# A change to a kernel

A Trainium2 kernel in Tile for eight cores. Each change is traced through the code before it is run; then its result is given, and at the end why.

## The inputs

From the reference program:

~~~python
kernel_name = 'mk_macaron_d1_jaxref_r8_6863ba'
~~~

The reference program's inputs, by name, type and shape, before any split over the cores:

~~~text
L0_attn_x: bfloat16 [8, 512, 128]
L0_attn_Wq: bfloat16 [128, 1024]
L0_attn_bq: bfloat16 [1024]
L0_attn_Wk: bfloat16 [128, 64]
L0_attn_bk: bfloat16 [64]
L0_attn_Wv: bfloat16 [128, 64]
L0_attn_bv: bfloat16 [64]
L0_attn_Wo: bfloat16 [1024, 128]
L0_attn_bo: bfloat16 [128]
L0_ffn_gate_w: bfloat16 [128, 8]
L0_ffn_gate_b: bfloat16 [8]
L0_ffn_w1: bfloat16 [8, 128, 128]
L0_ffn_b1: bfloat16 [8, 128]
L0_ffn_w2: bfloat16 [8, 128, 128]
L0_ffn_b2: bfloat16 [8, 128]
L0_ffn_w3: bfloat16 [8, 128, 128]
L0_ffn_b3: bfloat16 [8, 128]
~~~

## The kernel

This version passes the check below.

~~~python
from concourse import bass, mybir
ACT = mybir.ActivationFunctionType
ALU = mybir.AluOpType
AX = mybir.AxisListType
ENG = mybir.EngineType
F32 = mybir.dt.float32
BF = mybir.dt.bfloat16
F16 = mybir.dt.float16
ALL = [list(range(8))]
def input_shard_spec():
    return {"L0_attn_x": (("core_a", "core_b", "hbm"), None, None)}
def kernel(tc, ins, outs):
    nc = tc.nc
    out = outs[0]
    I = ins
    with tc.sbuf_pool(name="const", bufs=1) as cst, tc.sbuf_pool(name="work", bufs=1) as wk, tc.sbuf_pool(name="rot", bufs=2) as rot:
        ve = {n: cst.tile([128 if n == "a" else 64, 128], BF, name=f"ve{n}") for n in "ac"}
        xall = cst.tile([128, 8, 512], BF, name="xall")
        iall = cst.tile([64, 8, 512], BF, name="iall")
        nc.scalar.preload_act_table_set("natural_log_exp_and_others")
        with tc.collective(replica_groups=ALL, shared_outs=[ve["a"][:], ve["c"][:], xall[:], iall[:]], sems=4) as cc, \
                tc.manual_schedule(engines={ENG.PE, ENG.Activation, ENG.DVE, ENG.Pool}):
            body(tc, nc, I, out, cst, wk, rot, cc, ve, xall, iall)
def body(tc, nc, I, out, cst, wk, rot, cc, ve, xall, iall):
    sem = dict(zip("acxi", cc.sems))
    x = cst.tile([128, 4, 128], BF, name="x")
    nc.sync.dma_start(x[:], I["L0_attn_x"].rearrange("b (p j) d -> p (b j) d", j=4))
    rows = cst.tile([128, 128], BF, name="rows")
    nc.vector.memset(rows[:], 0.0)
    w1 = cst.tile([128, 8, 128], BF, name="w1")
    w2 = cst.tile([128, 8, 128], BF, name="w2")
    w3 = cst.tile([128, 8, 128], BF, name="w3")
    gw = cst.tile([128, 8], BF, name="gw")
    nb3 = cst.tile([128, 8, 128], BF, name="nb3")
    bvp = cst.tile([128, 64], BF, name="bvp")
    bop = cst.tile([128, 128], BF, name="bop")
    wk2 = cst.tile([128, 2, 64], BF, name="wk2")
    wv = cst.tile([128, 64], BF, name="wv")
    wq = cst.tile([128, 1024], BF, name="wq")
    wo = cst.tile([128, 8, 128], BF, name="wo")
    nc.sync.dma_start(rows[0:8, :], I["L0_ffn_b1"][:, :])
    nc.sync.dma_start(rows[8:16, :], I["L0_ffn_b2"][:, :])
    nc.sync.dma_start(w1[:], I["L0_ffn_w1"].rearrange("e d o -> d e o"))
    nc.sync.dma_start(rows[16:24, :], I["L0_attn_bq"].rearrange("(r c) -> r c", c=128))
    nc.sync.dma_start(rows[24:32, :], I["L0_ffn_b3"][:, :])
    nc.sync.dma_start(gw[:], I["L0_ffn_gate_w"][:, :])
    nc.sync.dma_start(w2[:], I["L0_ffn_w2"].rearrange("e d o -> d e o"))
    nc.sync.dma_start(nb3[:].rearrange("p e o -> p (e o)"), I["L0_ffn_b3"].rearrange("(a e) o -> a (e o)", a=1).to_broadcast([128, 1024]))
    nc.sync.dma_start(w3[:], I["L0_ffn_w3"].rearrange("e d o -> d e o"))
    nc.sync.dma_start(wk2[:, 0, :], I["L0_attn_Wk"][:, :])
    nc.sync.dma_start(wk2[:, 1, :], I["L0_attn_Wk"][:, :])
    nc.sync.dma_start(wv[:], I["L0_attn_Wv"][:, :])
    nc.sync.dma_start(wq[:], I["L0_attn_Wq"][:, :])
    nc.sync.dma_start(wo[:], I["L0_attn_Wo"].rearrange("(c p) o -> p c o", p=128))
    warm = cst.tile([128, 512], BF, name="warm")
    nc.vector.memset(warm[:], 0.0)
    eps = cst.tile([128, 1], F32, name="eps")
    nc.vector.memset(eps[:], 1e-5)
    mhalf = cst.tile([128, 1], F32, name="mhalf")
    nc.gpsimd.memset(mhalf[:], -0.5)
    onec = cst.tile([128, 1], BF, name="onec")
    nc.vector.memset(onec[:], 1.0)
    id32 = cst.tile([128, 128], F32, name="id32")
    nc.gpsimd.memset(id32[:], 1.0)
    nc.gpsimd.affine_select(out=id32[:], in_=id32[:], compare_op=ALU.is_equal, fill=0.0, base=0, pattern=[[-1, 128]], channel_multiplier=1)
    row0 = cst.tile([128, 128], BF, name="row0")
    nc.gpsimd.memset(row0[:], 0.0)
    nc.gpsimd.memset(row0[0:1, :], 1.0)
    nc.gpsimd.memset(bvp[:], 0.0)
    nc.gpsimd.memset(bop[:], 0.0)
    nc.sync.dma_start(bvp[0:1, :], I["L0_attn_bv"].rearrange("(a e) -> a e", a=1))
    nc.sync.dma_start(bop[0:1, :], I["L0_attn_bo"].rearrange("(a e) -> a e", a=1))
    id16 = cst.tile([128, 128], F16, name="id16")
    nc.vector.tensor_copy(id16[:], id32[:])
    idb = cst.tile([128, 128], BF, name="idb")
    nc.vector.tensor_copy(idb[:], id32[:])
    kT = wk.tile([128, 512], F16, name="kT")
    va = wk.tile([128, 4, 65], F16, name="va")
    nc.vector.memset(va[:, :, 64:65], 1.0)
    biasT = cst.tile([128, 32], F32, name="biasT")
    one32 = cst.tile([128, 128], F32, name="one32")
    nc.gpsimd.memset(one32[:], 1.0)
    two32 = cst.tile([128, 128], F32, name="two32")
    nc.gpsimd.memset(two32[:], 2.0)
    b3m = cst.tile([128, 2, 8], F32, name="b3m")
    nc.gpsimd.memset(b3m[:], 0.0)
    class LN:
        def __init__(s, nm):
            s.st = wk.tile([128, 4, 6], F32, name=f"st{nm}")
            s.mv = wk.tile([128, 4, 2], F32, name=f"mv{nm}")
            s.rs = wk.tile([128, 4], F32, name=f"rstd{nm}")
            s.nm = wk.tile([128, 4], F32, name=f"nmean{nm}")
        def bst(s, src, j):
            nc.vector.bn_stats(s.st[:, j, :], src)
        def bag(s, j):
            nc.vector.bn_aggr(s.mv[:, j, :], s.st[:, j, :])
        def stats(s, src, j):
            s.bst(src, j)
            s.bag(j)
        def rstd(s, lo, hi):
            js = slice(lo, hi)
            nc.scalar.activation(s.rs[:, js], s.mv[:, js, 1], ACT.Ln, bias=eps[:])
            nc.scalar.activation(s.rs[:, js], s.rs[:, js], ACT.Exp, scale=-0.5)
        def rstd_pool(s, lo, hi):
            nc.vector.tensor_scalar(s.rs[:, lo:hi], s.mv[:, lo:hi, 1], 1e-5, None, ALU.add)
            nc.gpsimd.tensor_tensor(s.rs[:, lo:hi], s.rs[:, lo:hi], mhalf[:].to_broadcast([128, hi - lo]), ALU.pow)
        def negm(s, lo, hi, eng=nc.vector):
            eng.tensor_scalar(s.nm[:, lo:hi], s.mv[:, lo:hi, 0], -1.0, None, ALU.mult)
        def norm(s, dst, src, j):
            nc.vector.tensor_scalar(dst, src, s.mv[:, j, 0:1], s.rs[:, j:j + 1], ALU.subtract, ALU.mult)
        def norm_pool(s, dst, src, j):
            nc.gpsimd.tensor_scalar(dst, src, s.nm[:, j:j + 1], s.rs[:, j:j + 1], ALU.add, ALU.mult)
    xn = wk.tile([128, 4, 128], F32, name="xn")
    hi = wk.tile([128, 4, 128], F16, name="hi")
    lo = wk.tile([128, 4, 128], F16, name="lo")
    hT = wk.tile([128, 512], F16, name="hT")
    lT = wk.tile([128, 512], F16, name="lT")
    h1 = wk.tile([128, 8, 512], BF, name="h1")
    h2 = wk.tile([128, 8, 512], BF, name="h2")
    y = wk.tile([128, 8, 512], BF, name="y")
    iTs = {n: wk.tile([128 if n == "a" else 64, 512], BF, name=f"iT{n}") for n in "ac"}
    def dummies(t, k, n=512):
        for _ in range(k):
            nc.tensor.matmul(t[:, 0:n], warm[:, 0:128], warm[:, 0:n], start=True, stop=True)
    def ffn(nm, pa, pb):
        iT = iTs[nm]
        R = 16 if nm == "a" else 8
        vp = pa.tile([128, 8], F32, name="vp")
        G = {}
        shifted = set(range(8))
        def layer12(e, layer, eng):
            ps = pb.tile([128, 512], F32, name="psa" if eng == "a" else "psd", bufs=3 if eng == "a" else 2)
            w, s_, dst = (w1, None, h1) if layer == 0 else (w2, h1, h2)
            nc.tensor.matmul(ps[:], w[:, e, :], hT[:] if layer == 0 else s_[:, e, :], start=True, stop=True)
            b = biasT[:, layer * 8 + e:layer * 8 + e + 1]
            if eng == "a":
                nc.scalar.activation(dst[:, e, :], ps[:], ACT.Relu, bias=b)
            else:
                nc.vector.tensor_scalar(dst[:, e, :], ps[:], b, 0.0, ALU.add, ALU.max)
        def c7bias(e=7):
            ps = pb.tile([128, 4, 128], F32, name="psa", bufs=3)
            nc.tensor.matmul(ps[:], idb[:, 24 + e:25 + e].to_broadcast([128, 128]), rows[:].unsqueeze(1).to_broadcast([128, 4, 128]), start=True, stop=True)
            return ps
        def layer3(e, eng="v", ps=None):
            if eng == "a":
                ps = c7bias(e) if ps is None else ps
                for j in range(4):
                    nc.tensor.matmul(ps[:, j, :], h2[:, e, j * 128:(j + 1) * 128], w3[:, e, :], start=False, stop=True, skip_group_check=True)
                nc.scalar.activation(y[:, e, :].rearrange("p (j o) -> p j o", j=4), ps[:], ACT.Relu)
                shifted.discard(e)
                return
            ps = pb.tile([128, 4, 128], F32, name="psd", bufs=2)
            for j in range(4):
                nc.tensor.matmul(ps[:, j, :], h2[:, e, j * 128:(j + 1) * 128], w3[:, e, :], start=True, stop=True)
            nc.vector.scalar_tensor_tensor(y[:, e, :].rearrange("p (j o) -> p j o", j=4), nb3[:, e, :].unsqueeze(1).to_broadcast([128, 4, 128]), -1.0, ps[:], ALU.mult, ALU.max)
        def vmm(e):
            for j in range(4):
                nc.tensor.matmul(vp[:, e:e + 1], y[:, e, j * 128:(j + 1) * 128], G["wh"][:, j, e:e + 1], start=(e == 0 and j == 0), stop=True, skip_group_check=True)
        def gate1():
            nc.gpsimd.tensor_tensor(lo[:], xn[:], hi[:], ALU.subtract)
        def gate2(cp=nc.vector.tensor_copy):
            tp2 = pa.tile([128, 512], F16, name="tp")
            for j in range(4):
                nc.tensor.transpose(tp2[:, j * 128:(j + 1) * 128], lo[:, j, :], id16[:])
            cp(lT[:], tp2[:])
        def logits():
            pt = pa.tile([128, 4, 8], F32, name="lg")
            for j in range(4):
                nc.tensor.matmul(pt[:, j, :], hT[:, j * 128:(j + 1) * 128], gw[:], start=j == 0, stop=True, skip_group_check=True)
            for j in range(4):
                nc.tensor.matmul(pt[:, j, :], lT[:, j * 128:(j + 1) * 128], gw[:], start=False, stop=True, skip_group_check=True)
            mx = wk.tile([128, 8], F32, name="mx")
            nc.vector.tensor_reduce(mx[:], pt[:].rearrange("p j e -> p e j"), axis=AX.X, op=ALU.max)
            G["pt"], G["mx"] = pt, mx
        def gmax():
            mt = pa.tile([8, 128], F32, name="tp")
            nc.tensor.transpose(mt[:], G["mx"][:], id32[:])
            nmx = wk.tile([8, 1], F32, name="nmx")
            nc.vector.tensor_reduce(nmx[:], mt[:], axis=AX.X, op=ALU.max, negate=True)
            dg = wk.tile([8, 8], F32, name="dg")
            nc.vector.tensor_scalar(dg[:], id32[0:8, 0:8], nmx[:], None, ALU.mult)
            G["dg"] = dg
        def gexp():
            pt = G["pt"]
            nc.tensor.matmul(pt[:], one32[0:8, :], G["dg"][:].unsqueeze(1).to_broadcast([8, 4, 8]), start=False, stop=True, skip_group_check=True)
            pu = wk.tile([128, 4, 8], F32, name="pu")
            nc.scalar.activation(pu[:], pt[:], ACT.Exp)
            G["pu"] = pu
        def gsum0():
            pj = wk.tile([128, 8], F32, name="pj")
            nc.vector.tensor_reduce(pj[:], G["pu"][:].rearrange("p j e -> p e j"), axis=AX.X, op=ALU.add)
            G["pj"] = pj
        def gsum():
            sp = pa.tile([128, 8], F32, name="tp")
            nc.tensor.matmul(sp[:], two32[:], G["pj"][:], start=True, stop=True)
            rs = wk.tile([128, 8], F32, name="rsum")
            nc.vector.reciprocal(rs[:], sp[:])
            pe = wk.tile([128, 4, 8], F32, name="pe")
            nc.vector.tensor_tensor(pe[:], G["pu"][:], rs[:].unsqueeze(1).to_broadcast([128, 4, 8]), ALU.mult)
            G["pe"] = pe
        def gate4b():
            pe = G["pe"]
            t8 = wk.tile([128, 4, 8], F32, name="t8")
            for j in range(4):
                nc.vector.max(t8[:, j, :], pe[:, j, :])
            ind = wk.tile([128, 4, 8], BF, name="ind")
            nc.vector.tensor_tensor(ind[:], pe[:], t8[:, :, 1:2].to_broadcast([128, 4, 8]), ALU.is_ge)
            wh = wk.tile([128, 4, 8], BF, name="wh")
            indr = wk.tile([128, 4, R, 8], BF, name="indr")
            if nm == "a":
                nc.gpsimd.tensor_tensor(wh[:], pe[:], ind[:], ALU.mult)
                for j in range(4):
                    nc.gpsimd.tensor_copy(indr[:, j], ind[:, j, :].unsqueeze(1).to_broadcast([128, R, 8]))
            else:
                nc.gpsimd.tensor_copy(indr[:], ind[:].unsqueeze(2).to_broadcast([128, 4, R, 8]))
                nc.gpsimd.tensor_tensor(wh[:], pe[:], ind[:], ALU.mult)
            G["indr"], G["wh"] = indr, wh
        def gate5():
            ip = pa.tile([8 * R, 512], BF, name="tp")
            for j in range(4):
                nc.tensor.transpose(ip[:, j * 128:(j + 1) * 128], G["indr"][:, j].rearrange("p a b -> p (a b)"), idb[:])
            (nc.vector.tensor_copy if nm == "a" else nc.scalar.copy)(iT[:], ip[:])
            if nm == "c":
                cc.remote_dma_broadcast_einops(iall[:], iT[:], remote_sem=sem["i"], repeat="R p f -> S p R f")
        def wsum0():
            sw = pa.tile([128, 8], F32, name="lg")
            for j in range(4):
                nc.tensor.matmul(sw[:], onec[:].to_broadcast([128, 128]), G["wh"][:, j, :], start=j == 0, stop=j == 3)
            cr = wk.tile([128, 8], F32, name="cr")
            nc.vector.tensor_tensor(cr[:], sw[:], b3m[:, nm == "c"], ALU.mult)
            G["cr"] = cr
        def wsum():
            nc.tensor.matmul(vp[:], id32[:], G["cr"][:], start=False, stop=True, skip_group_check=True)
        A, B, C = (lambda e, g="a": layer12(e, 0, g)), (lambda e, g="a": layer12(e, 1, g)), layer3
        if nm == "a":
            gate1()
            A(0), A(1, "v"), A(2), A(3, "v"), B(0)
            gate2()
            B(1), A(4)
            nc.gpsimd.tensor_copy(b3m[:, 0, 0:7], biasT[:, 24:31])
            nc.gpsimd.tensor_copy(b3m[:, 1, 0:6], biasT[:, 24:30])
            logits()
            B(2), C(0)
            gmax()
            A(5), C(1), B(3), C(2)
            gexp()
            A(6)
            gsum0()
            B(4), C(3)
            gsum()
            gate4b()
            A(7), B(5), C(4), B(6), B(7)
            C(5)
            cb = c7bias()
            vmm(0)
            wsum0()
            C(6)
            vmm(1)
            C(7, "a", cb)
            vmm(2), vmm(3), vmm(4), vmm(5)
            wsum()
            vmm(6), vmm(7)
            pd = pa.tile([128, 512], F32, name="lg")
            dummies(pd, 1)
            assert shifted == set(range(7))
        else:
            B(0), B(1)
            logits()
            gmax()
            B(2), C(0), B(3), C(1)
            gexp()
            B(4)
            gsum0()
            C(2), B(5)
            gsum()
            B(6)
            gate4b()
            C(3), B(7), C(4)
            C(6, "a")
            cb = c7bias()
            gate5()
            C(5)
            C(7, "a", cb)
            wsum0()
            vmm(0), vmm(1), vmm(2), vmm(3), vmm(4), vmm(6)
            vmm(5), vmm(7)
            dummies(pa.tile([128, 512], F32, name="lg"), 1)
            assert shifted == set(range(6))
        k = 16 if nm == "a" else 8
        vb = wk.tile([128, k], BF, name=f"vb{nm}")
        if nm == "c":
            nc.vector.tensor_tensor(vb[:], vp[:], G["cr"][:], ALU.add)
        else:
            nc.vector.tensor_copy(vb[:, 0:8], vp[:])
            nc.vector.tensor_tensor(vb[:, 8:16], vp[:], vb[:, 0:8], ALU.subtract)
        vt = pa.tile([k, 128], BF, name="tp")
        nc.tensor.transpose(vt[:], vb[:], idb[:])
        vh = wk.tile([k, 128], BF, name=f"vh{nm}")
        nc.vector.tensor_copy(vh[:], vt[:])
        i1 = cc.remote_dma_broadcast_einops(ve[nm][:], vh[:], remote_sem=sem[nm], repeat="R p f -> S (R p) f")
        if nm == "a":
            dummies(pd, 1, 448)
            gate5()
        return i1
    with tc.psum_pool(name="pa1", bufs=1, reuse_waits="tile") as pa, tc.psum_pool(name="pb1", bufs=4, reuse_waits="tile") as pb:
        wps = pa.tile([128, 512], F32, name="vp")
        dummies(wps, 9)
        bt = pa.tile([128, 32], BF, name="lg")
        L = LN("a")
        L.bst(x[:, 0, :], 0)
        L.bst(x[:, 1, :], 1)
        L.bag(0)
        L.bst(x[:, 2, :], 2)
        L.bag(1)
        L.rstd(0, 2)
        L.bst(x[:, 3, :], 3)
        L.bag(2)
        L.negm(0, 2, nc.gpsimd)
        L.bag(3)
        L.rstd(2, 4)
        L.negm(2, 4, nc.gpsimd)
        tps = [pb.tile([128, 256], F16, name="psa", bufs=3) for _ in range(2)]
        for j in range(4):
            L.norm(hi[:, j, :], x[:, j, :], j)
            L.norm_pool(xn[:, j, :], x[:, j, :], j)
            nc.tensor.transpose(tps[j // 2][:, (j % 2) * 128:(j % 2) * 128 + 128], hi[:, j, :], id16[:])
            if j == 1:
                nc.scalar.copy(hT[:, 0:256], tps[0][:])
        nc.tensor.transpose(bt[:], rows[0:32, :], idb[0:32, 0:32])
        nc.vector.tensor_copy(hT[:, 256:512], tps[1][:])
        nc.vector.tensor_copy(biasT[:], bt[:])
        dummies(wps, 2)
        inc_a = ffn("a", pa, pb)
    LC = LN("c")
    x1 = wk.tile([128, 4, 128], F32, name="x1")
    x2 = wk.tile([128, 4, 128], F32, name="x2")
    with tc.psum_pool(name="pav", bufs=1, reuse_waits="tile") as pav, tc.psum_pool(name="psc", bufs=3, reuse_waits="tile") as psc, \
            tc.psum_pool(name="pm", bufs=1, reuse_waits="tile") as pm:
        acc = [pm.tile([128, 128], F32, name="m")[:]]
        accr = pav.tile([128, 3, 128], F32, name="av")
        acc += [accr[:, j, :] for j in range(3)]
        nc.tensor.matmul(acc[0], idb[:], x[:, 0, :], start=True, stop=True)
        for _ in range(3):
            nc.tensor.matmul(accr[:], idb[:], x[:, 1:4, :], start=True, stop=True)
        kps = psc.tile([128, 2, 512], F32, name="sc")[:, 0]
        dma_ = psc.tile([128, 2, 512], F32, name="sc")
        dm = psc.tile([128, 2, 512], F32, name="sc")
        cc.wait_inc(sem["a"], inc_a, acquire=[ve["a"][:]])
        for j in range(4):
            nc.tensor.matmul(acc[j], iTs["a"][:, j * 128:(j + 1) * 128], ve["a"][:], start=False, stop=True, skip_group_check=True)
        L = LN("b")
        xa = wk.tile([128, 4, 128], F16, name="xa")
        xaT = wk.tile([128, 512], F16, name="xaT")
        steps = [(j, g) for j in range(4) for g in range(2)]
        n = len(steps)
        rcall = wk.tile([128, 16, 4], F32, name="rcall")
        qTs, wts, avs, ons, oTs = {}, {}, {}, {}, {}
        def qproj(i):
            j, g = steps[i]
            qp = pm.tile([128, 4, 128], F32, name="m")
            for u in range(4):
                pr = g * 4 + u
                nc.tensor.matmul(qp[:, u, :], wq[:, pr * 128:(pr + 1) * 128], xaT[:, j * 128:(j + 1) * 128], start=True, stop=True)
            qT = rot.tile([128, 4, 128], F16, name="qT")
            nc.vector.tensor_tensor(qT[:], qp[:], biasT[:, 16 + g * 4:20 + g * 4].unsqueeze(2).to_broadcast([128, 4, 128]), ALU.add)
            qTs[i] = [qT]
        def qproj0(qb):
            nc.tensor.matmul(qb, rows[:], idb[:, 18:20].unsqueeze(2).to_broadcast([128, 2, 128]), start=True, stop=True)
            yield
            qps = (pm.tile([128, 2, 128], F32, name="m")[:], qb)
            for u in range(4):
                nc.tensor.matmul(qps[u // 2][:, u % 2, :], wq[:, u * 128:(u + 1) * 128], xaT[:, 0:128], start=u < 2, stop=True, skip_group_check=True)
            qTs[0] = [wk.tile([128, 2, 128], F16, name=f"qT0{h}") for h in range(2)]
            nc.vector.tensor_tensor(qTs[0][0][:], qps[0], biasT[:, 16:18].unsqueeze(2).to_broadcast([128, 2, 128]), ALU.add)
            nc.scalar.copy(qTs[0][1][:], qps[1])
            yield
        def scores(i, c, sc=None):
            if c == 0:
                wts[i] = rot.tile([128, 4, 2, 4, 128], BF, name="wt_att")
            if sc is None:
                sc = psc.tile([128, 2, 512], F32, name="sc")
            for ab in range(2):
                pr_ = slice(ab * 64, ab * 64 + 64)
                w = 512 // len(qTs[i])
                for h, qT in enumerate(qTs[i]):
                    nc.tensor.matmul(sc[:, ab, h * w:(h + 1) * w], kT[pr_, c * 128:(c + 1) * 128], qT[pr_].rearrange("p a b -> p (a b)"), start=True, stop=True)
            nc.scalar.activation(wts[i][:, c].rearrange("p a h s -> p (a h s)"), sc[:].rearrange("p a s -> p (a s)"), ACT.Exp, scale=0.125)
        def av_mm(i, ab):
            avs[i, ab] = av = pav.tile([128, 4, 65], F32, name="av")
            for u in range(4):
                for c in range(4):
                    nc.tensor.matmul(av[:, u, :], wts[i][:, c, ab, u, :], va[:, c, :], start=c == 0, stop=c == 3)
        def av_part(i, ab, cs):
            av = avs[i, ab]
            for c in cs:
                for u in range(4):
                    nc.tensor.matmul(av[:, u, :], wts[i][:, c, ab, u, :], va[:, c, :], start=c == 0 and u == 0, stop=True, skip_group_check=True)
        def norm(i, ab):
            if ab == 0:
                ons[i] = rot.tile([128, 4, 2, 64], F16, name="on")
            av = avs[i, ab]
            rc = rcall[:, i * 2 + ab, :]
            nc.vector.reciprocal(rc, av[:, :, 64])
            nc.vector.tensor_tensor(ons[i][:, :, ab, :], av[:, :, 0:64], rc.unsqueeze(2).to_broadcast([128, 4, 64]), ALU.mult)
        def otr(i, ot):
            for u in range(4):
                nc.tensor.transpose(ot[:, u, :], ons[i][:, u].rearrange("p a d -> p (a d)"), id16[:])
            oT = rot.tile([128, 4, 128], F16, name="oT")
            nc.vector.tensor_copy(oT[:], ot[:])
            oTs[i] = oT
        def womm(i, wp, first=True):
            g = steps[i][1]
            for u in range(4):
                nc.tensor.matmul(wp[:], oTs[i][:, u, :], wo[:, g * 4 + u, :], start=first and u == 0, stop=True, skip_group_check=True)
            if g == 0:
                nc.tensor.matmul(wp[:], row0[:], bop[:], start=False, stop=True, skip_group_check=True)
        def addx(i, wp, r):
            j = steps[i][0]
            nc.vector.tensor_tensor(x2[:, j, :], wp[:], r[:, j, :], ALU.add)
        mt16 = lambda: pm.tile([128, 4, 128], F16, name="m")
        mt32 = lambda: pm.tile([128, 128], F32, name="m")
        wk2f = wk2[:].rearrange("p a b -> p (a b)")
        def tile_in(j, eng):
            tpa = dma_[:, j, 0:64].bitcast(F16)
            nc.tensor.transpose(tpa, xa[:, j, :], id16[:])
            eng(xaT[:, j * 128:(j + 1) * 128], tpa)
        def kproj(j0, j1, eng):
            kp = kps[:, j0 * 128:j1 * 128]
            nc.tensor.matmul(kp, wk2f, xaT[:, j0 * 128:j1 * 128], start=True, stop=True)
            eng(kT[:, j0 * 128:j1 * 128], kp)
        def vproj():
            vps = pm.tile([128, 4, 64], F32, name="m")
            nc.tensor.matmul(vps[:], row0[:], bvp[:].unsqueeze(1).to_broadcast([128, 4, 64]), start=True, stop=True)
            for c in range(4):
                nc.tensor.matmul(vps[:, c, :], xaT[:, c * 128:(c + 1) * 128], wv[:], start=False, stop=True, skip_group_check=True)
            nc.vector.tensor_copy(va[:, :, 0:64], vps[:])
        q0 = qproj0(dm[:, 1, 0:256].rearrange("p (a b) -> p a b", a=2))
        next(q0)
        dummies(dm[:, 0, :], 4)
        ca, cv = nc.scalar.copy, nc.vector.tensor_copy
        L.stats(acc[0], 0)
        L.rstd(0, 1)
        L.bst(acc[1], 1)
        L.bst(acc[2], 2)
        L.bag(1)
        L.bst(acc[3], 3)
        L.bag(2)
        L.norm(xa[:, 0, :], acc[0], 0)
        nc.vector.tensor_copy(x1[:, 0, :], acc[0])
        L.bag(3)
        L.rstd(1, 4)
        tile_in(0, cv)
        L.norm(xa[:, 1, :], acc[1], 1)
        dummies(dm[:, 0, :], 1)
        kproj(0, 1, ca)
        next(q0)
        L.norm(xa[:, 2, :], acc[2], 2)
        tile_in(1, ca)
        L.norm(xa[:, 3, :], acc[3], 3)
        scores(0, 0, dm)
        kproj(1, 2, cv)
        tpb = pm.tile([128, 256], F16, name="m")
        for j in (2, 3):
            nc.tensor.transpose(tpb[:, j * 128 - 256:j * 128 - 128], xa[:, j, :], id16[:])
        cv(xaT[:, 256:512], tpb[:])
        scores(0, 1, dma_)
        kproj(2, 4, cv)
        qproj(1)
        scores(0, 2)
        scores(0, 3)
        nc.vector.tensor_copy(x1[:, 1:4], accr[:])
        vproj()
        def wo_add(i):
            wp = mt32()
            womm(i, wp)
            j, g = steps[i]
            addx(i, wp, x2 if g else x1)
            if g:
                LC.stats(x2[:, j, :], j)
        for i in range(1, n):
            scores(i, 0)
            scores(i, 1)
            if i >= 3:
                wo_add(i - 3)
            if i + 2 == n:
                LC.negm(0, 2)
                LC.rstd_pool(0, 2)
            av_mm(i - 1, 0)
            norm(i - 1, 0)
            if i + 1 < n:
                qproj(i + 1)
            if i + 2 == n:
                for j in range(2):
                    LC.norm(hi[:, j, :], x2[:, j, :], j)
                    LC.norm_pool(xn[:, j, :], x2[:, j, :], j)
            scores(i, 2)
            if i + 1 == n:
                tp = pm.tile([128, 256], F16, name="m")
                for j in range(2):
                    nc.tensor.transpose(tp[:, j * 128:(j + 1) * 128], hi[:, j, :], id16[:])
                nc.vector.tensor_copy(hT[:, 0:256], tp[:])
            scores(i, 3)
            if i + 1 == n:
                otr(i - 2, mt16())
            av_mm(i - 1, 1)
            norm(i - 1, 1)
            if i >= 2 and i + 1 < n:
                otr(i - 2, mt16())
        i = n - 1
        t1 = psc.tile([128, 2, 512], F32, name="sc")
        for ab in range(2):
            avs[i, ab] = t1[:, ab, 0:260].rearrange("p (u d) -> p u d", u=4)
            av_part(i, ab, (0, 1))
        for ab in range(2):
            av_part(i, ab, (2,))
        for ab in range(2):
            av_part(i, ab, (3,))
        rc = rcall[:, i * 2:i * 2 + 2, :]
        av2 = t1[:, :, 0:260].rearrange("p a (u d) -> p a u d", u=4)
        nc.vector.reciprocal(rc, av2[:, :, :, 64])
        ot = pav.tile([128, 4, 128], F16, name="av")
        for u in range(4):
            nc.tensor.transpose(ot[:, u, :], ons[i - 1][:, u].rearrange("p a d -> p (a d)"), id16[:])
        oTs[i - 1] = rot.tile([128, 4, 128], F16, name="oT")
        nc.scalar.copy(oTs[i - 1][:], ot[:])
        wp5 = mt32()
        womm(i - 2, wp5)
        def bias1(dst, e0, ne, t):
            nc.tensor.matmul(dst, rows[:], idb[:, e0:e0 + ne].unsqueeze(2).to_broadcast([128, ne, t]), start=True, stop=True)
        t2 = psc.tile([128, 2, 512], F32, name="sc")
        t2v = t2[:].rearrange("p a (e t) -> p (a e) t", t=256)
        for e in range(4):
            nc.tensor.matmul(t2v[:, e, :], w1[:, e, :], hT[:, 0:256], start=True, stop=True)
        for e in range(4):
            nc.scalar.activation(h1[:, e, 0:256], t2v[:, e, :], ACT.Relu, bias=biasT[:, e:e + 1])
        onh = [wk.tile([128, 2, 2, 64], F16, name=f"onh{h}") for h in range(2)]
        for h in range(2):
            us = slice(2 * h, 2 * h + 2)
            nc.vector.tensor_tensor(onh[h][:].rearrange("p u a d -> p a u d"), av2[:, :, us, 0:64], rc[:, :, us].unsqueeze(3).to_broadcast([128, 2, 2, 64]), ALU.mult)
        nc.gpsimd.tensor_tensor(lo[:, 0:2], xn[:, 0:2], hi[:, 0:2], ALU.subtract)
        t3 = psc.tile([128, 2, 512], F32, name="sc")
        t3v = t3[:].rearrange("p a (e t) -> p (a e) t", t=256)
        def l1b(es):
            for e in es:
                nc.tensor.matmul(t3v[:, e, :], w1[:, 4 + e, :], hT[:, 0:256], start=False, stop=True, skip_group_check=True)
        okt = wk.tile([128, 64], F32, name="okt")
        okb = wk.tile([128, 64], BF, name="okb")
        okd = wk.tile([1, 64], F32, name="okd")
        flag = wk.tile([1, 1], F32, name="flag")
        rcf = rcall[:].rearrange("p a b -> p (a b)")
        bias1(t3v[:, 0:2, :], 4, 2, 256)
        oth = (pav.tile([128, 2, 128], F16, name="av")[:], t1[:, 0, 0:128].bitcast(F16).rearrange("p (a b) -> p a b", a=2))
        oTh = [wk.tile([128, 2, 128], F16, name=f"oTh{h}") for h in range(2)]
        nc.vector.tensor_scalar(okt[:], rcf, 1e30, None, ALU.is_le)
        for h in range(2):
            for u in range(2):
                nc.tensor.transpose(oth[h][:, u, :], onh[h][:, u].rearrange("p a d -> p (a d)"), id16[:])
            nc.vector.tensor_copy(oTh[h][:], oth[h])
            if h == 0:
                addx(i - 2, wp5, x2)
                nc.vector.scalar_tensor_tensor(okb[:], rcf, 1e-26, okt[:], ALU.is_ge, ALU.mult)
                bias1(t3v[:, 2:4, :], 6, 2, 256)
        l1b((0, 1))
        wp3 = pm.tile([128, 128], F32, name="m")
        womm(i - 1, wp3)
        LC.stats(x2[:, 2, :], 2)
        LC.negm(2, 3, nc.gpsimd)
        LC.rstd_pool(2, 3)
        g = steps[i][1]
        for u in range(4):
            nc.tensor.matmul(wp3[:], oTh[u // 2][:, u % 2, :], wo[:, g * 4 + u, :], start=False, stop=True, skip_group_check=True)
        fps_ = t1[0:1, 1, 0:64]
        nc.tensor.matmul(fps_, onec[:], okb[:], start=True, stop=True)
        nc.scalar.activation(okd[:], fps_, ACT.Copy, accum_out=flag[:])
        l1b((2, 3))
        addx(i, wp3, x1)
        LC.stats(x2[:, 3, :], 3)
        LC.norm_pool(hi[:, 2, :], x2[:, 2, :], 2)
        LC.negm(3, 4, nc.gpsimd)
        t4 = psc.tile([128, 4, 128], F32, name="sc")
        tB = psc.tile([128, 2, 512], F32, name="sc")
        tpx = tB[:, 0, 0:128].bitcast(F16).rearrange("p (a b) -> p a b", a=2)
        t4 = (t4[:], tB[:, 1].rearrange("p (e t) -> p e t", t=128))
        l3 = (pm.tile([128, 4, 128], F32, name="m"), pav.tile([128, 4, 128], F32, name="av"))
        for h in range(2):
            bias1(t4[h], 4 * h, 4, 128)
            bias1(l3[h][:], 4 * h, 4, 128)
        nc.tensor.transpose(tpx[:, 0, :], hi[:, 2, :], id16[:])
        LC.rstd(3, 4)
        nc.scalar.copy(hT[:, 256:384], tpx[:, 0, :])
        nc.scalar.activation(h1[:, 4:8, 0:256], t3v, ACT.Relu)
        all_ok = 0x46000000
        fv = nc.values_load(flag[0:1, 0:1].bitcast(mybir.dt.int32), min_val=0, max_val=all_ok)
        with tc.If(fv != all_ok):
            qf = wk.tile([128, 128], F16, name="qf")
            bqs = wk.tile([128, 1], F32, name="bqs")
            nm = wk.tile([128, 1], F32, name="nm")
            wf = wk.tile([128, 512], BF, name="wf")
            wT = wk.tile([128, 4, 128], BF, name="wT")
            rf = wk.tile([128, 1], F32, name="rf")
            sg = t3[:, 0, :]
            wtp = t3[:, 1, 0:256].bitcast(BF)
            xt = wk.tile([128, 128], F16, name="xt")
            xr = wk.tile([128, 1, 128], F32, name="xr")
            wqs = wk.tile([128, 128], BF, name="wqs")
            wos = wk.tile([128, 128], BF, name="wos")
            onf = wk.tile([128, 2, 64], F16, name="onf")
            oTf = wk.tile([128, 128], F16, name="oTf")
            with tc.For_i(0, 4, 1) as jr:
                nc.vector.tensor_copy(xt[:], xaT[:, bass.ds(jr * 128, 128)])
                nc.vector.tensor_copy(xr[:], x1[:, bass.ds(jr, 1), :])
                wp = sg[:, 0:128]
                nc.tensor.matmul(wp, row0[:], bop[:], start=True, stop=True)
                nc.vector.tensor_tensor(xr[:, 0, :], wp, xr[:, 0, :], ALU.add)
                with tc.For_i(0, 8, 1) as pr:
                    nc.vector.tensor_copy(wqs[:], wq[:, bass.ds(pr * 128, 128)])
                    nc.vector.tensor_copy(wos[:].rearrange("p (a b) -> p a b", a=1), wo[:, bass.ds(pr, 1), :])
                    nc.vector.tensor_copy(bqs[:], biasT[:, bass.ds(pr + 16, 1)])
                    qp = t3[:, 1, 384:512]
                    nc.tensor.matmul(qp, wqs[:], xt[:], start=True, stop=True)
                    nc.vector.tensor_scalar(qf[:], qp, bqs[:], None, ALU.add)
                    for ab in range(2):
                        pr_ = slice(ab * 64, ab * 64 + 64)
                        nc.tensor.matmul(sg, qf[pr_, :], kT[pr_, :], start=True, stop=True)
                        nc.vector.tensor_reduce(nm[:], sg, axis=AX.X, op=ALU.max, negate=True)
                        nc.vector.tensor_scalar(nm[:], nm[:], 0.125, None, ALU.mult)
                        nc.scalar.activation(wf[:], sg, ACT.Exp, bias=nm[:], scale=0.125)
                        for c in range(4):
                            nc.tensor.transpose(wtp[:, c * 128:(c + 1) * 128], wf[:, c * 128:(c + 1) * 128], idb[:])
                        nc.vector.tensor_copy(wT[:].rearrange("p a b -> p (a b)"), wtp)
                        avf = t3[:, 1, 300:365]
                        for c in range(4):
                            nc.tensor.matmul(avf, wT[:, c, :], va[:, c, :], start=c == 0, stop=c == 3)
                        nc.vector.reciprocal(rf[:], avf[:, 64:65])
                        nc.vector.tensor_scalar(onf[:, ab, :], avf[:, 0:64], rf[:], None, ALU.mult)
                    ot = wtp[:, 0:128].bitcast(F16)
                    nc.tensor.transpose(ot, onf[:].rearrange("p a d -> p (a d)"), id16[:])
                    nc.vector.tensor_copy(oTf[:], ot)
                    wp = sg[:, 0:128]
                    nc.tensor.matmul(wp, oTf[:], wos[:], start=True, stop=True)
                    nc.vector.tensor_tensor(xr[:, 0, :], wp, xr[:, 0, :], ALU.add)
                nc.vector.tensor_copy(x2[:, bass.ds(jr, 1), :], xr[:])
            for j in range(4):
                LC.stats(x2[:, j, :], j)
            LC.negm(0, 4, nc.gpsimd)
            LC.rstd_pool(0, 4)
            for j in range(3):
                LC.norm(hi[:, j, :], x2[:, j, :], j)
                if j < 2:
                    LC.norm_pool(xn[:, j, :], x2[:, j, :], j)
            nc.gpsimd.tensor_tensor(lo[:, 0:2], xn[:, 0:2], hi[:, 0:2], ALU.subtract)
            for j in range(3):
                nc.tensor.transpose(wtp[:, j * 128:(j + 1) * 128].bitcast(F16), hi[:, j, :], id16[:])
            nc.vector.tensor_copy(hT[:, 0:384], wtp[:, 0:384].bitcast(F16))
            for e in range(8):
                nc.tensor.matmul(sg[:, 0:256], w1[:, e, :], hT[:, 0:256], start=True, stop=True)
                nc.scalar.activation(h1[:, e, 0:256], sg[:, 0:256], ACT.Relu, bias=biasT[:, e:e + 1])
        LC.norm(hi[:, 3, :], x2[:, 3, :], 3)
        for j in range(2, 4):
            LC.norm_pool(xn[:, j, :], x2[:, j, :], j)
        nc.gpsimd.tensor_tensor(lo[:, 2:4], xn[:, 2:4], hi[:, 2:4], ALU.subtract)
        nc.tensor.transpose(tpx[:, 1, :], hi[:, 3, :], id16[:])
        nc.vector.tensor_copy(hT[:, 384:512], tpx[:, 1, :])
        def l1(dst, e0, lo_):
            for e in range(4):
                nc.tensor.matmul(dst[:, e, :], w1[:, e0 + e, :], hT[:, lo_:lo_ + 128], start=False, stop=True, skip_group_check=True)
        l1(t4[0], 0, 256)
        nc.scalar.activation(h1[:, 0:4, 256:384], t4[0], ACT.Relu)
        lot = psc.tile([128, 512], F16, name="sc")
        l1(l3[0], 0, 384)
        l1(t4[1], 4, 256)
        for e in (0, 2):
            nc.vector.tensor_scalar(h1[:, e:e + 2, 384:512], l3[0][:, e:e + 2], 0.0, None, ALU.max)
        nc.scalar.activation(h1[:, 4:8, 256:384], t4[1], ACT.Relu)
        l1(l3[1], 4, 384)
        for j in range(4):
            nc.tensor.transpose(lot[:, j * 128:(j + 1) * 128], lo[:, j, :], id16[:])
        nc.vector.tensor_copy(lT[:], lot[:])
        nc.vector.tensor_scalar(h1[:, 4:8, 384:512], l3[1][:], 0.0, None, ALU.max)
    with tc.psum_pool(name="pa2", bufs=1, reuse_waits="tile") as pa, tc.psum_pool(name="pb2", bufs=4, reuse_waits="tile") as pb:
        xs = wk.tile([128, 512], BF, name="xs")
        nc.gpsimd.tensor_copy(xs[:], x2[:].rearrange("p a b -> p (a b)"))
        cc.remote_dma_broadcast_einops(xall[:], xs[:], remote_sem=sem["x"], repeat="R p f -> S p R f")
        inc_c = ffn("c", pa, pb)
    ob = wk.tile([128, 8, 512], BF, name="ob")
    ov = out.rearrange("b (p j) d -> p b (j d)", j=4)
    with tc.psum_pool(name="pf", bufs=1, reuse_waits="tile") as pf:
        cc.wait_inc(sem["x"], 16, acquire=[xall[:]])
        fh = [[pf.tile([128, 2, 128], F32, name=f"f{b}{h}") for h in range(2)] for b in range(2)]
        fps = {b: pf.tile([128, 4, 128], F32, name=f"fp{b}") for b in (2, 3, 4, 6)}
        def base(b):
            if b < 2:
                nc.tensor.matmul(fh[b][1][:].rearrange("p a b -> p (a b)"), idb[:], xall[:, b, 256:512], start=True, stop=True)
            elif b % 2 == 0:
                nc.tensor.matmul(fps[b][:].rearrange("p a b -> p (a b)"), idb[:], xall[:, b, :], start=True, stop=True)
        for b in (0, 1, 2, 4, 6):
            base(b)
        cc.wait_inc(sem["i"], 16, acquire=[iall[:]])
        cc.wait_inc(sem["c"], inc_c, acquire=[ve["c"][:]])
        for b in range(8):
            if b in (5, 7):
                fps[b] = pf.tile([128, 4, 128], F32, name=f"f0{b // 7}")
            dst = [fh[b][j // 2][:, j % 2, :] if b < 2 else fps[b][:, j, :] for j in range(4)]
            onv = (0, 1) if b < 2 else range(4) if b % 2 else ()
            for j in range(4):
                nc.tensor.matmul(dst[j], iall[:, b, j * 128:(j + 1) * 128], ve["c"][:], start=j in onv, stop=True, skip_group_check=True)
            def evac(ps, lo_, on_dve):
                w = slice(lo_, lo_ + 128 * ps.shape[1])
                src = ps[:].rearrange("p a b -> p (a b)")
                if on_dve:
                    nc.vector.tensor_tensor(ob[:, b, w], src, xall[:, b, w], ALU.add)
                else:
                    nc.scalar.copy(ob[:, b, w], src)
            if b < 2:
                evac(fh[b][0], 0, True)
                evac(fh[b][1], 256, False)
            else:
                evac(fps[b], 0, b % 2 == 1)
            if b in (0, 1, 2, 4, 6, 7):
                b0 = {4: 3, 6: 5}.get(b, b)
                nc.sync.dma_start(ov[:, b0:b + 1, :], ob[:, b0:b + 1, :])
~~~

## The check

Each version is built for the chip and then run in the instruction-level simulator with its race detector on. The run must end, and the outputs must be finite and agree with the reference within bounds. A version can fail by a data race, a semaphore race, a deadlock, NaN or inf, wrong values, a read of memory that it has not written, or a refusal by the build. The simulator fills memory that was never written with NaN and refuses most reads of bytes that still belong to an earlier tile. Tile gives a tile its slot at its first write; tiles of one tag take their slots in the order in which the code first writes them, while other ready work may be reordered; a deadlock over slots is found when the kernel is built.

## Change 1, to the kernel above

~~~diff
--- before.py
+++ after.py
@@ -581,7 +581,7 @@
         tB = psc.tile([128, 2, 512], F32, name="sc")
         tpx = tB[:, 0, 0:128].bitcast(F16).rearrange("p (a b) -> p a b", a=2)
         t4 = (t4[:], tB[:, 1].rearrange("p (e t) -> p e t", t=128))
-        l3 = (pm.tile([128, 4, 128], F32, name="m"), pav.tile([128, 4, 128], F32, name="av"))
+        l3 = (psc.tile([128, 4, 128], F32, name="sc"), pav.tile([128, 4, 128], F32, name="av"))
         for h in range(2):
             bias1(t4[h], 4 * h, 4, 128)
             bias1(l3[h][:], 4 * h, 4, 128)
@@ -666,7 +666,7 @@
                 nc.tensor.matmul(dst[:, e, :], w1[:, e0 + e, :], hT[:, lo_:lo_ + 128], start=False, stop=True, skip_group_check=True)
         l1(t4[0], 0, 256)
         nc.scalar.activation(h1[:, 0:4, 256:384], t4[0], ACT.Relu)
-        lot = psc.tile([128, 512], F16, name="sc")
+        lot = pm.tile([128, 512], F16, name="m")
         l1(l3[0], 0, 384)
         l1(t4[1], 4, 256)
         for e in (0, 2):
~~~

### Trace

1. Hunk 1 moves `l3[0]`, a `[128, 4, 128]` F32 tile (2048 bytes per partition), from pool `pm`, tag "m", to pool `psc`, tag "sc". `l3[1]` stays in `pav`. Hunk 2 moves `lot`, `[128, 512]` F16 (1024 bytes), from `psc` tag "sc" to `pm` tag "m". No semaphore, index or operand view changes.

2. Pool sizes. `pav` has bufs=1 and one bank. `psc` has bufs=3, and its widest tile is `[128, 2, 512]` F32, 4096 bytes, so two banks a slot and six in all. `pm` has bufs=1 and one bank. The sum is 8 banks, and the Trainium skill's PSUM page gives 8 banks per partition. Neither move enlarges a slot, so space closes. `psc` still has exactly three slots.

3. Shape and legality of the moved tiles. `bias1(l3[h][:], 4 * h, 4, 128)` writes 4×128 = 512 fp32, one bank, from the start of the slot, so each matmul stays in one bank. The transposes into `lot` write F16 from F16 `lo`, at 256-byte steps within one bank. Both are legal.

4. `lot` in "m". Is the single "m" slot free? The previous "m" tile is now `wp3`, whose last reader is `addx(i, wp3, x1)` on DVE, before the `tc.If`. The first transpose into `lot` comes after `l1(l3[1], 4, 384)`, much later, and the wait points backward. Its copy `nc.vector.tensor_copy(lT[:], lot[:])` ends its life. This closes: `addx(i, wp3, x1)` is earlier than every `lot` write.

5. The "sc" tiles at the tail, in order of first write: `t1` (av_part), `t2` (w1 matmuls), `t3` (`bias1(t3v[:, 0:2, :], 4, 2, 256)`), then `t4`, then `tB` or `l3[0]`. The loop at h=0 runs `bias1(t4[0])` then `bias1(l3[0])`; at h=1 it runs `bias1(t4[1])`, which is the first write to `tB`, then `bias1(l3[1])`. So the first-write order is `t4`, `l3[0]`, `tB`.

6. Which of the three slots come free for these three tiles?
 - `t2`: its last accesses are `nc.scalar.activation(h1[:, e, 0:256], t2v[:, e, :], ...)` for e=0..3. All precede the bias loop, so this slot frees.
 - `t1`: `av2` is read by the `onh` multiplies, `oth[1]` is copied to `oTh[1]`, and `fps_` is read by `nc.scalar.activation(okd[:], fps_, ACT.Copy, accum_out=flag[:])`. All precede, so this slot frees.
 - `t3`: after the bias loop come `nc.scalar.activation(h1[:, 4:8, 0:256], t3v, ACT.Relu)` and, inside `tc.If(fv != all_ok)`, `sg = t3[:, 0, :]`, `wtp = t3[:, 1, 0:256].bitcast(BF)`, `avf` and `qp`, down to the last `nc.tensor.matmul(sg[:, 0:256], ...)` and its activation. This slot frees only after the `If`.

7. Assignment. `t4` takes one of the slots of `t2` and `t1`, and `l3[0]` takes the other. `tB`, the third, must have the slot of `t3`. Could `t4` or `l3[0]` give one back first? `t4` is written again by `l1(t4[0], 0, 256)` and `l3[0]` by `l1(l3[0], 0, 384)`, both after the `If`, so neither frees early. Four tiles (`t3`, `t4`, `l3[0]`, `tB`) are thus live together on three slots.

8. Could the PE run the `If` first and write `tB` afterwards? `manual_schedule(engines={ENG.PE, ENG.Activation, ENG.DVE, ENG.Pool})` keeps PE in code order, and `bias1(t4[1], ...)` stands ahead of the `If`. The write waits for the release of `t3`, while that release depends on PE matmuls in the `If` queued behind that very write. Even before the `If`, `nc.tensor.transpose(tpx[:, 0, :], ...)` also needs `tB`, and its `nc.scalar.copy(hT[:, 256:384], tpx[:, 0, :])` stands ahead of the `t3v` Relu on ACT. The cycle closes twice, once on PE alone. Whether the branch is taken at run time does not matter, since its accesses count for the release when slots are assigned.

9. Correction check on the count: before the change, only `t4` and `tB` were asked for ahead of the `If`, taking the slots of `t2` and `t1`. `lot` came after the `If` and could take that of `t3`. The change puts a third request ahead of the release, so the count differs exactly there.

10. Remaining places: `l3[0]` reads by the two `tensor_scalar` calls are unchanged and would be written first by `bias1`. No wait on `cc` semaphores is altered. No collision or uninitialised read is reached.

11. Forecast: the only fault is the slot cycle on tag "sc", certain on every schedule that keeps PE in code order. It is met while the kernel is built, as a deadlock, before any value is computed.

Verdict before the run: it deadlocks (chance of passing: 3 in 100).

### Result

The version deadlocked.

~~~text
concourse.bass_interp.DeadlockException: Deadlock detected!
Tile sc_1197 (needed by I-1202, InstMatmult from kernel.py::529) is waiting for a slot of tag 'sc' (without tag= or offset=, a tile's tag is its name) of pool 'psc' (bufs=3); all of that tag's slots are held by sc_1151, sc_1196, sc_1198.
If the tiles on a line above must be live at the same time, raise bufs= for their tag or give some of them another tag.
Core 0, ins I-1203, InstMatmult from kernel.py::529 deadlocked waiting for instruction I-1202, InstMatmult from kernel.py::529 to start in instruction I-1203
Core 0, ins I-1204, InstMatmult from kernel.py::588 deadlocked waiting for instruction I-1203, InstMatmult from kernel.py::529 to start in instruction I-1204
Core 0, ins I-1204, InstMatmult from kernel.py::588 deadlocked waiting for instruction I-1202, InstMatmult from kernel.py::529 to start in instruction I-1204
Core 0, ins I-1207, InstTensorCopy from kernel.py::590 deadlocked waiting for instruction I-1204, InstMatmult from kernel.py::588 to complete in instruction I-1207
Core 0, ins I-1207, InstTensorCopy from kernel.py::590 deadlocked waiting for instruction I-1202, InstMatmult from kernel.py::529 to complete in instruction I-1207
Core 0, ins I-1208, InstActivation from kernel.py::591 deadlocked waiting for instruction I-1207, InstTensorCopy from kernel.py::590 to start in instruction I-1208
Core 0, ins I-1211, InstTensorLoad from kernel.py::593 deadlocked waiting for instruction I-1208, InstActivation from kernel.py::591 to start in instruction I-1211
Core 0, ins I-1212, InstTensorLoad from kernel.py::593 deadlocked waiting for instruction I-1204, InstMatmult from kernel.py::588 to start in instruction I-1212
Core 0, ins I-1223, BassTileConditionalBlock from kernel.py::594 deadlocked waiting for instruction I-1207, InstTensorCopy from kernel.py::590 to complete in instruction I-1223
Core 0, ins I-1223, BassTileConditionalBlock from kernel.py::594 deadlocked waitin
~~~

## Why change 1 failed

Another version passed the same check. Against the failing version:

~~~diff
--- before.py
+++ after.py
@@ -128,8 +128,9 @@
         vp = pa.tile([128, 8], F32, name="vp")
         G = {}
         shifted = set(range(8))
-        def layer12(e, layer, eng):
-            ps = pb.tile([128, 512], F32, name="psa" if eng == "a" else "psd", bufs=3 if eng == "a" else 2)
+        def layer12(e, layer, eng, psd=False):
+            tag = "psd" if psd or eng == "v" else "psa"
+            ps = pb.tile([128, 512], F32, name=tag, bufs=3 if tag == "psa" else 2)
             w, s_, dst = (w1, None, h1) if layer == 0 else (w2, h1, h2)
             nc.tensor.matmul(ps[:], w[:, e, :], hT[:] if layer == 0 else s_[:, e, :], start=True, stop=True)
             b = biasT[:, layer * 8 + e:layer * 8 + e + 1]
@@ -231,7 +232,7 @@
             G["cr"] = cr
         def wsum():
             nc.tensor.matmul(vp[:], id32[:], G["cr"][:], start=False, stop=True, skip_group_check=True)
-        A, B, C = (lambda e, g="a": layer12(e, 0, g)), (lambda e, g="a": layer12(e, 1, g)), layer3
+        A, B, C = (lambda e, g="a": layer12(e, 0, g)), (lambda e, g="a", p=False: layer12(e, 1, g, p)), layer3
         if nm == "a":
             gate1()
             A(0), A(1, "v"), A(2), A(3, "v"), B(0)
@@ -264,7 +265,7 @@
             dummies(pd, 1)
             assert shifted == set(range(7))
         else:
-            B(0), B(1)
+            B(0), B(1, "a", True)
             logits()
             gmax()
             B(2), C(0), B(3), C(1)
@@ -581,7 +582,7 @@
         tB = psc.tile([128, 2, 512], F32, name="sc")
         tpx = tB[:, 0, 0:128].bitcast(F16).rearrange("p (a b) -> p a b", a=2)
         t4 = (t4[:], tB[:, 1].rearrange("p (e t) -> p e t", t=128))
-        l3 = (psc.tile([128, 4, 128], F32, name="sc"), pav.tile([128, 4, 128], F32, name="av"))
+        l3 = (pm.tile([128, 4, 128], F32, name="m"), pav.tile([128, 4, 128], F32, name="av"))
         for h in range(2):
             bias1(t4[h], 4 * h, 4, 128)
             bias1(l3[h][:], 4 * h, 4, 128)
@@ -666,7 +667,7 @@
                 nc.tensor.matmul(dst[:, e, :], w1[:, e0 + e, :], hT[:, lo_:lo_ + 128], start=False, stop=True, skip_group_check=True)
         l1(t4[0], 0, 256)
         nc.scalar.activation(h1[:, 0:4, 256:384], t4[0], ACT.Relu)
-        lot = pm.tile([128, 512], F16, name="m")
+        lot = psc.tile([128, 512], F16, name="sc")
         l1(l3[0], 0, 384)
         l1(t4[1], 4, 256)
         for e in (0, 2):
~~~

The message reports a slot cycle on tag "sc" of `psc` (bufs=3). By creation order and access order, likely `sc_1151` is `t3`, `sc_1196` is `t4`, `sc_1197` is `tB` and `sc_1198` is the new `l3[0]`.

In the `for h in range(2)` loop the first writes are `bias1(t4[0], ...)`, then `bias1(l3[0][:], ...)`, then `bias1(t4[1], ...)`, the first write to `tB`. `t1` and `t2` are finished, so their slots go to `t4` and `l3[0]`. `tB` needs the slot of `t3`, which is still to be read by `nc.scalar.activation(h1[:, 4:8, 0:256], t3v, ACT.Relu)` and used inside `tc.If`. `t4` and `l3[0]` are needed after the `If`. That makes four live tiles on three slots.

The wait closes on itself: I-1202 waits for a slot, I-1203 and I-1204 wait for I-1202, the copy I-1207 waits for I-1204, the Relu I-1208 waits for I-1207, and the `If` block I-1223 waits for I-1207. So `t3` is never released.

The deciding rule is Tile's: a tile takes its slot at its first write and keeps it until its accessors finish. The check's text gives the first half, and the message shows three tiles still holding their slots; the second half is Tile's release rule, which no printed line states.

In the kernel that passed, `l3[0]` sat in `pm`, so only `t4` and `tB` asked before the `If`. The fourth hunk puts that back, a real cure. The fifth returns `lot` to "sc", where `t3` is free after the `If`.

On a chip. The build stops while the instructions are being ordered, so no program exists and nothing reaches a chip.

The trace in hindsight. Steps 5 to 7 decided it: first-write order `t4`, `l3[0]`, `tB`, against freed slots of `t2` and `t1` only. The count recomputes as four live tiles on three slots, and the holders in the message, likely `t3`, `t4` and `l3[0]`, agree. The space sum of step 2 (6 + 1 + 1 = 8 banks) also holds.



Step 8 rested on `manual_schedule` keeping code order on its engines, which no printed line defines. The message settles it, since I-1203 waits for I-1202 "to start". It also settles that ACT holds order there, as I-1208 waits for I-1207. That the `If`'s accesses count toward the release of `t3` was assumed; the Relu alone already closes the cycle, so the verdict did not need it.

To carry over. When a PSUM tile moves to another pool's tag, list that tag's tiles by first write and, for each, the last access of the tile whose slot it must take. If that access stands behind the new first write on an in-order engine, or depends on work that does, the slots can never be handed over.
